# A change to a kernel

A Trainium2 kernel in Tile. Each change is traced through the code before it is run; then its result is given, and at the end why.

## The inputs

From the reference program:

~~~python
kernel_name = 'mk_seq_preln_d2_jaxref_r4_440ab6'
~~~

The reference program's inputs, by name, type and shape:

~~~text
L0_attn_x: float32 [8, 512, 256]
L0_attn_gamma: float32 [256]
L0_attn_beta: float32 [256]
L0_attn_w_qkv: float32 [768, 256]
L0_ffn_w_gate: float32 [704, 256]
L0_ffn_w_up: float32 [704, 256]
L0_ffn_w_down: float32 [256, 704]
L1_attn_Wq: float32 [256, 256]
L1_attn_bq: float32 [256]
L1_attn_Wk: float32 [256, 256]
L1_attn_bk: float32 [256]
L1_attn_Wv: float32 [256, 256]
L1_attn_bv: float32 [256]
L1_attn_Wo: float32 [256, 256]
L1_attn_bo: float32 [256]
L1_ffn_w_gate: int32 [768, 256]
L1_ffn_w_up: int32 [768, 256]
L1_ffn_w_down: int32 [256, 768]
~~~

## The kernel

This version passes the check below. Parts that the changes do not touch are left out, as marked.

~~~python
from contextlib import ExitStack
import numpy as np
import concourse.bass as bass
import concourse.tile as tile
from concourse import mybir
from concourse.masks import make_identity
from concourse._compat import with_exitstack
F32 = mybir.dt.float32
BF16 = mybir.dt.bfloat16
F32R = mybir.dt.float32r
I32 = mybir.dt.int32
U16 = mybir.dt.uint16
AF = mybir.ActivationFunctionType
ALU = mybir.AluOpType
AX = mybir.AxisListType
P = 128
B, S, D = 8, 512, 256
H, HD = 16, 16
HP = 32
NT = S // P
NE = D // P
NC = 4
NB = 3
NX = 6
KF = 96
QS = (0, 0, 0, 1, 1, 2)
KS = (0, 1, 2, 0, 1, 0)
F1, F2 = 704, 768
WIN = 64
NW = S // WIN
EPS = 1e-5
FAR = 1e30
QSCALE = HD ** -0.5
SIXTH_UP = float(np.nextafter(np.float32(1.0 / 6.0), np.float32(1.0)))
DOWN = 1.0 - 2.0**-24
MAGIC = 2.0**22 * (1.0 + 2.0**-7)
STEP = 1.0 / 127.0
EXACT = 2048.0
ONES = float(np.array([0x3F803F80], np.uint32).view(np.float32)[0])
# ... lines 40 to 62 left out
):
    nc = tc.nc
    ctx.enter_context(nc.allow_non_contiguous_dma(reason="biases as columns"))
    const = ctx.enter_context(tc.tile_pool(name="const", bufs=1))
    qk = tc.alloc_tile_pool(name="qk", bufs=1, side="right")
    wp = tc.alloc_tile_pool(name="weights0", bufs=1, side="right")
    xp = ctx.enter_context(tc.tile_pool(name="resid", bufs=1))
    small = ctx.enter_context(tc.tile_pool(name="small", bufs=4))
    ps2 = ctx.enter_context(tc.tile_pool(name="ps2", bufs=3, space=bass.MemoryType.PSUM))
    ps1 = ctx.enter_context(tc.tile_pool(name="ps1", bufs=2, space=bass.MemoryType.PSUM))
    hbm = ctx.enter_context(tc.tile_pool(name="hbm", bufs=3, space=bass.MemoryType.DRAM))
    def psum2(name):
        return ps2.tile([P, 2, 512], F32, tag="pair", name=name)
    def psum1(name):
        return ps1.tile([P, 512], F32, tag="one", name=name)
    X = []
    for b in range(B):
        X.append(xp.tile([P, NT, D], F32, tag=f"x{b}", name=f"x{b}"))
    def load_x(b):
        nc.sync.dma_start(X[b], x[b].rearrange("(t p) e -> p t e", p=P))
    for t in range(NT):
        nc.sync.dma_start(X[0][:, t, :], x[0, t * P : (t + 1) * P, :])
    qkv_raw = wp.tile([P, NE, 3 * D], F32, tag="raw", name="qkv_raw")
# ... lines 86 to 88 left out
    gcol = const.tile([P, NE], F32, tag="gcol", name="gcol")
    bcol = const.tile([P, NE], F32, tag="bcol", name="bcol")
# ... lines 91 to 94 left out
    ident = const.tile([P, P], F32, tag="ident", name="ident")
    make_identity(nc, ident)
    minus_b = const.tile([P, P], BF16, tag="minusb", name="minus_b")
    nc.vector.tensor_scalar(minus_b, ident, -1.0, None, ALU.mult)
    mhalf = const.tile([P, NT], F32, tag="mhalf", name="mhalf")
    nc.gpsimd.memset(mhalf, -0.5)
    def keep(t, pattern, base, mult):
        nc.gpsimd.affine_select(
            out=t, in_=t, compare_op=ALU.is_ge, fill=FAR, base=base,
            pattern=pattern, channel_multiplier=mult,
        )
    def only(t, base, sign):
        shape = list(t.shape)
        nc.gpsimd.affine_select(
            out=t, in_=t, compare_op=ALU.is_ge, fill=0.0, base=base,
            pattern=[[0, n] for n in shape[1:-1]] + [[sign, shape[-1]]],
            channel_multiplier=-sign,
        )
    turn = [0]
    def evacuate(dst, src):
        turn[0] += 1
        if turn[0] % 2:
            nc.scalar.copy(dst, src)
        else:
            nc.vector.tensor_copy(dst, src)
    def row_stats(src, tag, twice=False, pinned=False):
        st = small.tile([P, NT, 6], F32, tag="st", name=f"st_{tag}")
        mv = small.tile([P, NT, 2], F32, tag="mv", name=f"mv_{tag}")
# ... lines 123 to 127 left out
        ve = small.tile([P, NT], F32, tag="ve", name=f"ve_{tag}")
        nc.vector.tensor_scalar(ve, mv[:, :, 1], EPS, None, ALU.add)
        rs = small.tile([P, NT], F32, tag="rs", name=f"rs_{tag}")
# ... lines 131 to 133 left out
        mr = small.tile([P, NT], F32, tag="mr", name=f"mr_{tag}")
        nc.vector.scalar_tensor_tensor(mr, mv[:, :, 0], -1.0, rs, ALU.mult, ALU.mult)
        return rs, mr
    def normalize(dst, src, stats, ts=range(NT)):
        rs, mr = stats
        for t in ts:
            nc.scalar.activation(
                dst[:, t, :], src[:, t, :], AF.Identity,
                bias=mr[:, t : t + 1], scale=rs[:, t : t + 1],
            )
    def transposed(dst, src, tag, cs=range(NE), cols=None, pinned=False):
        for c in cs:
            pt = psum1(f"pt_{tag}_{c}")
            for t in range(NT):
                ins = nc.tensor.transpose(
                    pt[:, t * P : (t + 1) * P], src[:, t, c * P : (c + 1) * P], ident
                )
                if pinned:
                    tc.keep_in_program_order(ins)
            if cols is None:
                evacuate(dst[:, c, :], pt)
            else:
                nc.scalar.activation(
                    dst[:, c, :], pt, AF.Identity, bias=cols[1][:, c : c + 1],
                    scale=cols[0][:, c : c + 1],
                )
    def quantize(pool, dst, src, rows, nb, tag, exact):
        full = [rows, nb, 16]
        def wide(t):
            return t.unsqueeze(2).to_broadcast(full)
        def tmp(what, dt=F32):
            t = pool.tile([P, 1024], dt, tag=what, name=f"{what}_{tag}")
            return t[:rows, : nb * 16]
        def blocks(t):
            return t.rearrange("p (n k) -> p n k", k=16)
        def stat(what):
            t = pool.tile([P, 64], F32, tag=what, name=f"{what}_{tag}")
            return t[:rows, :nb]
# ... lines 172 to 213 left out
        if exact:
# ... lines 215 to 222 left out
            nc.vector.tensor_tensor(mg, mg, xn, ALU.subtract)
        else:
            nc.scalar.activation(mg, xn, AF.Abs, scale=MAGIC)
            yield
            nc.vector.scalar_tensor_tensor(xn, mg, MAGIC, xn, ALU.max, ALU.subtract)
            yield
            nc.vector.scalar_tensor_tensor(xn, mg, MAGIC, xn, ALU.max, ALU.subtract)
        nc.gpsimd.tensor_tensor(dst, blocks(mg) if exact else dst, wide(sc), ALU.mult)
        yield
    PAIRS = ((0, 0), (0, 1), (1, 0))
    def split(pool, hi, lo, src, name):
        n = src.free_size()
        full = pool.tile([P, 512], F32, tag="full", name=f"full_{name}", bufs=1)[:, :n]
        nc.scalar.copy(hi, src)
        nc.scalar.copy(full, src)
        nc.gpsimd.tensor_tensor(lo, full, hi.bitcast(F32), ALU.subtract)
    slow = []
    tail = [[]]
    own = const.tile([P, 8], F32, tag="own", name="own")
    nc.gpsimd.memset(own, 0.0)
# ... lines 243 to 247 left out
    VP = []
    def padded_values(pool, n, engine):
        v = pool.tile([P, NT, H, HP], F32, tag=f"vp{n}", name=f"vp{n}", bufs=1)
        engine.memset(v, 0.0)
        nc.gpsimd.memset(v[:, :, :, HD : HD + 1], 1.0)
        VP[n:] = [v]
    padded_values(const, 0, nc.vector)
    wmask = const.tile([P, P], BF16, tag="wmask", name="wmask")
# ... lines 256 to 259 left out
    wmask0 = const.tile([P, P], BF16, tag="wmask0", name="wmask0")
    nc.gpsimd.tensor_copy(wmask0, wmask)
    keep(wmask0, [[1, P]], -WIN, 0)
    def upper(t):
        return t.bitcast(BF16).rearrange("p t a (h two) -> p t a h two", two=2)[:, :, :, :, 1]
    def pin(ins):
        tc.keep_in_program_order(ins)
    def units_tiles(pool, n, what):
        q = pool.tile([P, 8, S], BF16, tag=f"qq{n}", name=f"qq{n}_{what}", bufs=1)
        k = pool.tile([P, 8, S], BF16, tag=f"kk{n}", name=f"kk{n}_{what}", bufs=1)
        nc.vector.tensor_copy(
            k[KF:].bitcast(F32), own[KF:].unsqueeze(2).to_broadcast([32, 8, S // 2])
        )
        return q, k
    QK = [units_tiles(qk, n, "both") for n in range(2)]
    def attention(home, banded, stats, norm, spin, wq_s, wk_s, wv_s, qcol, kcol, bv_bc, post, filler):
        QQ, KK = [q for q, _ in QK], [k for _, k in QK]
        xT = {}
        def values(b, t2):
            vp = VP[b % 2]
            pv = psum1(f"pv_{b}_{t2}")
            for t in (t2, t2 + 1):
                for e in range(NE):
                    pin(nc.tensor.matmul(
                        pv[:, (t - t2) * D : (t - t2 + 1) * D],
                        lhsT=xT[b][:, e, t * P : (t + 1) * P], rhs=wv_s[:, e, :],
                        start=(e == 0), stop=(e == NE - 1),
                    ))
            for t in (t2, t2 + 1):
                src = pv[:, (t - t2) * D : (t - t2 + 1) * D].rearrange("p (h d) -> p h d", d=HD)
                if bv_bc is None:
                    nc.scalar.copy(vp[:, t, :, 0:HD], src)
                else:
                    nc.vector.tensor_tensor(
                        vp[:, t, :, 0:HD], src,
                        bv_bc.rearrange("p (h d) -> p h d", d=HD), ALU.add,
                    )
        VQ = []
        def shifted(b):
            nc.sync.dma_start(VQ[b % 2][:WIN], VP[b % 2][:WIN])
            nc.sync.dma_start(VQ[b % 2][WIN:, 1:], VP[b % 2][WIN:, : NT - 1])
        def pieces(b, m, w, col, name):
# ... lines 302 to 307 left out
            if home[2]:
                t = home[0].tile(
                    [P, 3, S], BF16, tag=f"{name}p", name=f"{name}p_{b}_{m}", bufs=home[2]
                )
            else:
                t = home[3](f"{name}p_{b}_{m}")
            r = home[0].tile(
                [P, S], F32, tag="rem" if home[2] else "full", name=f"{name}r_{b}_{m}",
                bufs=home[2] or 1,
            )
            if col is None:
                nc.scalar.copy(t[:, 0], pp)
                nc.vector.tensor_tensor(r, pp, t[:, 0], ALU.subtract)
            else:
                nc.scalar.activation(t[:, 0], pp, AF.Identity, bias=col[:, m : m + 1])
                nc.vector.scalar_tensor_tensor(
# ... lines 324 to 326 left out
        IN_HBM = {}
        def store(t, r, name):
            ins = nc.gpsimd.tensor_copy(t[:, 1], r)
            if banded:
                pin(ins)
            nc.gpsimd.tensor_tensor(t[:, 2], r, t[:, 1], ALU.subtract)
            far = hbm.tile([3, HD, 8, S], BF16, tag=name[0], name=f"{name}_hbm{int(banded)}")
            for a in range(3):
                nc.sync.dma_start(far[a].rearrange("d h n -> h d n"), t[:, a])
            return far
        def fetch(dst, slots, far):
            s = 0
            while s < 6:
                e = s + 1
                while e < 6 and slots[e] == slots[e - 1] + 1:
                    e += 1
                nc.sync.dma_start(
                    dst[HD * s : HD * e],
                    far[slots[s] : slots[s] + e - s].rearrange("a d h n -> (a d) h n"),
                )
                s = e
        HALF = {}
        def load_q(u):
            HALF[u, 0] = pieces(*u, wq_s, qcol, "q")
        def load_k(u):
            HALF[u, 1] = pieces(*u, wk_s, kcol, "k")
        def stores(u, i):
            IN_HBM[u, i] = store(*HALF.pop((u, i)), f"{'qk'[i]}{u[0]}_{u[1]}")
        def land(u):
            n = (2 * u[0] + u[1]) % NB
            fetch(QQ[n], QS, IN_HBM.pop((u, 0)))
            fetch(KK[n], KS, IN_HBM.pop((u, 1)))
        def turned(b, c):
            if c == 0:
                xT[b] = home[0].tile(
                    [P, NE, S], F32, tag="yT1", name=f"yT{int(banded)}_{b}", bufs=home[1]
                )
            spin(b, c, xT[b])
        units = [(b, m) for b in range(B) for m in range(2)]
        quads = [(b, m, g) for b, m in units for g in range(2)]
        MX = {}
        def scores(i):
            b, m, g = quads[i]
            n = (2 * b + m) % NB
            q, k = QQ[n], KK[n]
            hs = [4 * g + j for j in range(4)]
            MX[i] = small.tile([P, NT, 3, 4], F32, tag="mx", name=f"mx_{b}_{m}_{g}")
            mx = MX[i][:, :, 0, :]
            def causal(t, js):
                w = (t + 1) * P
                per = 512 // w
                sc = psum2(f"s_{b}_{m}_{g}_{js[0]}_{t}")
                for i0 in range(0, len(js), per):
                    part = js[i0 : i0 + per]
                    bank = sc[:, i0 // per, : len(part) * w]
                    for a, j in enumerate(part):
                        pin(nc.tensor.matmul(
                            bank[:, a * w : (a + 1) * w],
                            lhsT=q[:KF, hs[j], t * P : w], rhs=k[:KF, hs[j], :w],
                            start=(a == 0), stop=False, skip_group_check=True,
                        ))
                    pin(nc.tensor.matmul(
                        bank.rearrange("p (i k) -> p i k", k=w)[:, :, t * P :],
                        lhsT=minus_b, rhs=cmask[:, : len(part), :],
                        start=False, stop=True, skip_group_check=True,
                    ))
                dst = mx[:, t, js[0] : js[0] + len(js)]
                if len(js) <= per:
                    src = sc[:, 0, : len(js) * w].rearrange("p (i k) -> p i k", k=w)
                else:
                    src = sc[:, :, : per * w].rearrange("p a (i k) -> p a i k", k=w)
                    dst = dst.rearrange("p (a i) -> p a i", i=per)
                nc.vector.tensor_reduce(dst, src, AX.X, ALU.max)
            def band(t2):
                sc = psum2(f"s_{b}_{m}_{g}_{t2}")
                for t in (t2, t2 + 1):
                    bank = sc[:, t - t2, :].rearrange("p (j k) -> p j k", k=P)
                    two = ((0, WIN), (WIN, P))
                    for p0, p1 in two:
                        mask = wmask0 if t == p0 == 0 else wmask
                        pin(nc.tensor.matmul(
                            bank[p0:p1], lhsT=minus_b[:, p0:p1],
                            rhs=mask.unsqueeze(1).to_broadcast([P, 4, P]), start=True, stop=False,
                            skip_group_check=True,
                        ))
                    for j in range(4):
                        for p0, p1 in two:
                            q0 = t * P + p0
                            lo = max(0, q0 - WIN)
                            pin(nc.tensor.matmul(
                                bank[p0:p1, j, lo + WIN - q0 :],
                                lhsT=q[:KF, hs[j], q0 : q0 + WIN], rhs=k[:KF, hs[j], lo : q0 + WIN],
                                start=False, stop=(j == 3), skip_group_check=True,
                            ))
                nc.vector.tensor_reduce(
                    mx[:, t2 : t2 + 2, :], sc.rearrange("p t (j k) -> p t j k", k=P), AX.X, ALU.max
                )
            if banded:
                return [lambda t2=t2: band(t2) for t2 in range(0, NT, 2)]
            return [
                lambda t=t, js=list(range(j, j + size)): causal(t, js)
                for t, size in ((3, 2), (2, 2), (1, 4), (0, 4)) for j in range(0, 4, size)
            ]
        def maxima(i):
            mx = MX[i]
            for a in range(2):
                nc.vector.tensor_tensor(
                    mx[:, :, a + 1, :], mx[:, :, a, :], upper(mx)[:, :, a, :], ALU.subtract
                )
        def max_rows(i):
            b, m, g = quads[i]
            pc = upper(MX.pop(i))
            q = QQ[(2 * b + m) % NB]
            pm = psum1(f"pm_{b}_{m}_{g}")
            for t in range(NT):
                pin(nc.tensor.matmul(
                    pm[KF : KF + 12, t * P : (t + 1) * P],
                    lhsT=pc[:, t].rearrange("p a h -> p (a h)"), rhs=minus_b,
                    start=True, stop=True,
                ))
            rows = q[KF : KF + 12, 4 * g : 4 * g + 4]
            if banded:
                nc.scalar.copy(rows[:, 0], pm[KF : KF + 12])
                nc.vector.tensor_copy(rows[:, 1:], rows[:, 0:1].to_broadcast([12, 3, S]))
            else:
                nc.scalar.copy(rows[:, 0:2], pm[KF : KF + 12].unsqueeze(1).to_broadcast([12, 2, S]))
                nc.vector.tensor_copy(rows[:, 2:4], rows[:, 0:2])
        class Outputs:
            def __init__(self, i):
                b, m, g = self.at = quads[i]
                self.n = (2 * b + m) % NB
                self.c = 2 * m + g
                self.hs = [4 * g + j for j in range(4)]
                self.ex = {}
                self.o = None
            def tiles(self):
                if banded:
                    return [lambda j=j: self.band([j, j + 1]) for j in (0, 2)]
                return [
                    lambda t=t, js=list(range(j, j + size)): self.causal(t, js)
                    for t, size in ((0, 2), (1, 2), (2, 4), (3, 4)) for j in range(0, 4, size)
                ]
            def causal(self, t, js):
                b, m, g = self.at
                q, k = QQ[self.n], KK[self.n]
                w = S - t * P
                per = 512 // w
                sc = psum2(f"t_{b}_{self.c}_{js[0]}_{t}")
                for i0 in range(0, len(js), per):
                    part = js[i0 : i0 + per]
                    bank = sc[:, i0 // per, : len(part) * w]
                    for a, j in enumerate(part):
                        pin(nc.tensor.matmul(
                            bank[:, a * w : (a + 1) * w],
                            lhsT=k[: KF + 12, self.hs[j], t * P : (t + 1) * P],
                            rhs=q[: KF + 12, self.hs[j], t * P : S],
                            start=(a == 0), stop=(a == len(part) - 1), skip_group_check=True,
                        ))
                ex = home[0].tile(
                    [P, 2, 512], F32, tag="ex", name=f"ex_{b}_{self.c}_{js[0]}_{t}", bufs=NX
                )
                banks = (len(js) + per - 1) // per
                used = min(per, len(js)) * w
                nc.scalar.activation(
                    ex[:, :banks, :used], sc[:, :banks, :used], AF.Exp, scale=QSCALE
                )
                if per * w == 512:
                    diag = ex.rearrange("p a (i k) -> p (a i) k", k=w)[:, : len(js), :P]
                else:
                    diag = ex[:, :banks, :P]
                only(diag, 0, 1)
                for a, j in enumerate(js):
                    self.ex[t, j] = ex[:, a // per, (a % per) * w : (a % per + 1) * w]
            def band(self, js):
                b, m, g = self.at
                q, k = QQ[self.n], KK[self.n]
                sc = psum2(f"t_{b}_{self.c}_{js[0]}")
                for a, j in enumerate(js):
                    h = self.hs[j]
                    pin(nc.tensor.matmul(
                        sc[WIN:, a, :WIN], lhsT=k[: KF + 12, h, :WIN], rhs=q[: KF + 12, h, :WIN],
                        start=True, stop=True, skip_group_check=True,
                    ))
                    for n in range(NW):
                        k0, p0 = n * WIN, n % 2 * WIN
                        hi = min(S, k0 + 2 * WIN)
                        pin(nc.tensor.matmul(
                            sc[p0 : p0 + WIN, a, k0:hi], lhsT=k[: KF + 12, h, k0 : k0 + WIN],
                            rhs=q[: KF + 12, h, k0:hi], start=True, stop=True,
                            skip_group_check=True,
                        ))
                ex = home[0].tile(
                    [P, 2, S], F32, tag="ex", name=f"ex_{b}_{self.c}_{js[0]}", bufs=NX
                )
                nc.scalar.activation(ex, sc, AF.Exp, scale=QSCALE)
                by = ex.rearrange("p a (n two x) -> p (a n) two x", two=2, x=WIN)
                only(by[:WIN, :, 0, :], 0, 1)
                only(by[WIN:, :, 1, :], 0, 1)
                only(by[:WIN, :, 1, :], -1, -1)
                only(by[WIN:, :, 0, :], -1, -1)
                nc.gpsimd.memset(ex[WIN:, :, :WIN], 0.0)
                for a, j in enumerate(js):
                    self.ex[j] = ex[:, a, :]
            def sums(self, ts):
                b, m, g = self.at
                c = self.c
                vp = VP[b % 2]
                if self.o is None:
                    self.o = psum1(f"po_{b}_{c}")
                for t in ts:
                    for j in range(4):
                        pin(nc.tensor.matmul(
                            self.o[HP * j : HP * (j + 1), t * P :],
                            lhsT=vp[:, t, 4 * c + j, :], rhs=self.ex[t, j],
                            start=(t == 0), stop=(t == NT - 1),
                        ))
            def banded_sums(self):
                b, m, g = self.at
                self.o = psum1(f"po_{b}_{self.c}")
                for n in range(NW):
                    for j in range(4):
                        pin(nc.tensor.matmul(
                            self.o[HP * j : HP * (j + 1), n * WIN : (n + 1) * WIN],
                            lhsT=(VP if n % 2 else VQ)[b % 2][:, n // 2, 4 * self.c + j, :],
                            rhs=self.ex[j][:, n * WIN : (n + 1) * WIN], start=True, stop=True,
                        ))
            def copy(self):
                b, m, g = self.at
                self.oT = home[0].tile([P, S], F32, tag="oT", name=f"oT_{b}_{self.c}", bufs=2)
                nc.scalar.copy(self.oT, self.o)
            def finish(self):
                b, m, g = self.at
                c = self.c
                pt = psum1(f"pot_{b}_{c}")
                for t in range(NT):
                    pin(nc.tensor.transpose(
                        pt[:, t * P : (t + 1) * P], self.oT[:, t * P : (t + 1) * P], ident
                    ))
                ptv = pt.rearrange("p (t j d) -> p t j d", t=NT, j=4)
                rz = small.tile([P, NT, 4], F32, tag="rz", name=f"rz_{b}_{c}")
                nc.vector.reciprocal(rz, ptv[:, :, :, HD])
                post(b, c, ptv[:, :, :, 0:HD], rz.unsqueeze(3).to_broadcast([P, NT, 4, HD]))
        count = [0]
        def step():
            count[0] += 1
            if filler is not None and count[0] % 10 in (0, 3, 6):
                next(filler, None)
        def opening():
            norm(0)
            yield
            for c in range(NE):
                turned(0, c)
                yield
            for u in units[:2]:
# ... lines 581 to 587 left out
                if u[1] == 0:
                    values(0, 0)
                    values(0, 2)
                    yield
            if banded:
                for s in scores(0):
                    s()
# ... lines 595 to 598 left out
        def body():
            q, k = units_tiles(home[0], 2, int(banded))
            QQ.append(q)
            KK.append(k)
            padded_values(home[0], 1, nc.gpsimd)
            if banded:
                for n in range(2):
                    v = home[0].tile([P, NT, H, HP], F32, tag=f"vq{n}", name=f"vq{n}", bufs=1)
                    nc.gpsimd.memset(v[WIN:, 0], 0.0)
                    VQ.append(v)
                shifted(0)
            norm(1)
            for i in range(1 if banded else 0, 2):
                for s in scores(i):
                    s()
                maxima(i)
            max_rows(0)
            for c in range(NE):
                turned(1, c)
            load_q(units[2])
            stores(units[2], 0)
            load_k(units[2])
            stores(units[2], 1)
            land(units[2])
            last = None
            for i in range(len(quads) + 1):
                ts, ss, cur = [], [], None
                if i < len(quads):
                    cur = Outputs(i)
                    ts = cur.tiles()
                    if i + 2 < len(quads):
                        ss = scores(i + 2)
                c, r = i // 4, i % 4
                nT = 2 if banded else 6
                side = {p: [] for p in range(nT)}
                def at(p, fn):
                    side[p].append(fn)
                p1, p2, p3 = (0, 1, 0) if banded else (1, 2, 3)
                f1, f2, f3 = (0, 1, 1) if banded else (0, nT - 2, nT - 1)
                if last is not None and not banded:
                    at(p1, lambda: last.sums((2, 3)))
                    at(p1, lambda: last.copy())
                if last is not None:
                    at(p2, lambda: last.finish())
                if r == 0 and c + 1 < B:
                    at(f2 if banded else f1, lambda: values(c + 1, 0))
                if r == (2 if banded else 0) and c + 1 < B:
                    at(f1 if banded else f2, lambda: values(c + 1, 2))
                    if banded:
                        at(f1, lambda: shifted(c + 1))
                if r == 2 and c + 2 < B:
                    at(f1, lambda: turned(c + 2, 0))
                    at(f3, lambda: turned(c + 2, 1))
                if r == 0 and c + 2 < B:
                    at(f3, lambda: stats(c + 2))
                if r == 1 and c + 2 < B:
                    for t in range(NT):
                        at(t % nT, lambda t=t: norm(c + 2, [t]))
                if r % 2 and i // 2 + 3 < len(units):
                    at(f1, lambda: load_q(units[i // 2 + 3]))
                    at(f2, lambda: load_k(units[i // 2 + 3]))
                    at(f3, lambda: stores(units[i // 2 + 3], 0))
                if tail[0]:
                    for p, fn in tail[0].pop(0):
                        at(p, fn)
                if last is not None and banded:
                    at(p1, lambda: last.banded_sums())
                if i + 1 < len(quads):
                    at(p3, lambda: max_rows(i + 1))
                if last is not None and banded:
                    at(p1, lambda: last.copy())
                if cur and not banded:
                    at(f3, lambda: cur.sums((0, 1)))
                if slow:
                    at(f2, slow.pop(0))
                if r % 2 == 0 and i and i // 2 + 2 < len(units):
                    at(p1, lambda: stores(units[i // 2 + 2], 1))
                    at(f2, lambda: land(units[i // 2 + 2]))
                for p in range(max(len(ts), nT if last else 0)):
                    if p < len(ss):
                        ss[p]()
                        step()
                    if p < len(ts):
                        ts[p]()
                        step()
                    for fn in side[p]:
                        fn()
                if ss:
                    maxima(i + 2)
                last = cur
            for group in tail[0]:
                for p, fn in group:
                    fn()
        return opening, body
    wg1 = wp.tile([P, NE, F1], F32, tag="wg1", name="wg1")
    wu1 = wp.tile([P, NE, F1], F32, tag="wu1", name="wu1")
    NH = (F1 + P - 1) // P
    wd1 = wp.tile([P, NH, D], F32, tag="wd1", name="wd1")
    nc.gpsimd.memset(wd1[F1 % P :, NH - 1, :], 0.0)
    def hidden(k):
        return min(P, F1 - k * P)
    def quantized_weights(pool):
        R = 88
        for w, dst, nm in ((w_gate, wg1, "g"), (w_up, wu1, "u")):
            for half in range(2):
                raw = pool.tile([P, 1024], F32, tag="raw", name=f"raw_{nm}{half}", bufs=2)
                rv = raw[:R].rearrange("p (c e) -> p c e", c=4)
                nc.sync.dma_start(
                    rv, w[half * 352 : (half + 1) * 352, :].rearrange("(c p) e -> p c e", p=R)
                )
                blocks = raw[:R].rearrange("p (n k) -> p n k", k=16)
                yield from quantize(pool, blocks, blocks, R, 64, f"w{nm}{half}", True)
                yield
                yield
                for e in range(NE):
                    pt = psum1(f"pw_{nm}_{half}_{e}")
                    for i in range(4):
# ... lines 716 to 718 left out
                        ))
                    nc.scalar.copy(dst[:, e, half * 352 : (half + 1) * 352], pt[:, :352])
                    yield
        for o in range(NE):
            raw = pool.tile([P, 1024], F32, tag="raw", name=f"raw_d{o}", bufs=2)
            nc.sync.dma_start(raw[:, :F1], w_down[o * P : (o + 1) * P, :])
            blocks = raw[:, :F1].rearrange("p (n k) -> p n k", k=16)
            yield from quantize(pool, blocks, blocks, P, F1 // 16, f"wd{o}", True)
            yield
            yield
            for k0, k1 in ((0, 3), (3, NH)):
# ... lines 730 to 735 left out
                for k in range(k0, k1):
                    n = hidden(k)
                    nc.scalar.copy(
                        wd1[:n, k, o * P : (o + 1) * P], pt[:n, (k - k0) * P : (k - k0 + 1) * P]
                    )
                yield
    YT = {}
    def normed(pool, tag, b):
        if tag == "raw":
            y = pool.tile([P, 1024], F32, tag="raw", name=f"fy_{b}", bufs=2)
            y = y.rearrange("p (t e) -> p t e", t=NT)
        else:
            y = pool.tile([P, NT, D], F32, tag=tag, name=f"fy_{b}", bufs=1)
        normalize(y, X[b], row_stats(X[b], f"f{b}"))
        return y
    def quantized(pool, y, b, home):
# ... lines 752 to 754 left out
        if b:
            yT = [
                home.tile([P, NE, S], F32R, tag=f"yT{i}", name=f"fyT{i}_{b}") for i in range(2)
            ]
        else:
            yT = wp.tile([P, NE, S], F32, tag="fyT", name="fyT_0")
        for c in range(NE):
# ... lines 762 to 768 left out
            if b:
                split(pool, yT[0][:, c, :], yT[1][:, c, :], pt, f"f{b}_{c}")
            else:
                nc.scalar.copy(yT[:, c, :], pt)
            if c == 0:
                yield
        YT[b] = yT
    def before_ffn(pool):
# ... lines 777 to 782 left out
        high = HALVES["pool"] = tc.alloc_tile_pool(name="halves", bufs=1, side="right")
        for t, nm, homes in (
            (wg1, "wg", (high, high)), (wu1, "wu", (high, high)), (YT[0], "y", (wp, wp)),
        ):
            tags = (f"{nm}h", f"{nm}l") if nm != "y" else ("wg1", "wu1")
            hi, lo = HALVES[nm] = [
                h.tile(list(t.shape), F32R, tag=tag, name=f"{nm}_{tag}") for h, tag in zip(homes, tags)
            ]
            for e in range(NE):
                nc.scalar.copy(hi[:, e], t[:, e])
                nc.gpsimd.tensor_tensor(lo[:, e], t[:, e], hi[:, e].bitcast(F32), ALU.subtract)
                yield
        YT[0] = HALVES["y"]
    HALVES = {}
    wqp = tc.alloc_tile_pool(name="wquant", bufs=1, side="right")
    with tc.tile_pool(name="attn0", bufs=2) as ap:
        cmask = ap.tile([P, 4, P], BF16, tag="cmask", name="cmask", bufs=1)
# ... lines 800 to 802 left out
        Y = {}
        ready0 = {}
        def stats0(b):
            ready0[b] = row_stats(X[b], f"a{b}", twice=True, pinned=True)
        def norm0(b, ts=range(NT)):
            if b not in ready0:
                stats0(b)
            if 0 in ts:
                Y[b] = ap.tile([P, NT, D], F32, tag="y", name=f"y_{b}", bufs=1)
            normalize(Y[b], X[b], ready0[b], ts)
        def spin0(b, c, dst):
            transposed(dst, Y[b], f"a{b}", [c], (gcol, bcol), True)
        def post0(b, c, o, rz):
            tmp = ap.tile([P, NT, 4, HD], F32, tag="on", name=f"on_{b}_{c}")
            nc.vector.tensor_tensor(tmp, o, rz, ALU.mult)
            xs = X[b][:, :, c * 64 : (c + 1) * 64]
            nc.gpsimd.tensor_tensor(xs, xs, tmp.rearrange("p t j d -> p t (j d)"), ALU.add)
# ... lines 820 to 823 left out
        for _ in opening0():
            pass
        body0()
        for _ in fill:
            pass
    late = ctx.enter_context(tc.tile_pool(name="late", bufs=1))
    raw1 = late.tile([P, 3, NE, D], F32, tag="raw1", name="raw1")
    for i, w in enumerate((wq, wk, wv)):
        nc.sync.dma_start(raw1[:, i], w.rearrange("(c p) f -> p c f", p=P))
    wo1 = late.tile([P, NE, D], F32, tag="wo1", name="wo1")
    nc.sync.dma_start(wo1, wo.rearrange("(c p) f -> p c f", p=P))
    bv_bc = const.tile([P, D], F32, tag="bvb", name="bv_bc")
    nc.sync.dma_start(bv_bc, bv.partition_broadcast(P))
    bo_bc = const.tile([P, D], F32, tag="bob", name="bo_bc")
    nc.sync.dma_start(bo_bc, bo.partition_broadcast(P))
    cols = []
    for v, nm in ((bq, "qcol1"), (bk, "kcol1")):
        t = const.tile([P, 2], F32, tag=nm, name=nm)
        nc.sync.dma_start(t, v.rearrange("(m p) -> p m", p=P))
        cols.append(t)
    qcol1, kcol1 = cols
    home1 = [None, 1, 2, None]
    O = {}
    Y = {}
    ready1 = {}
    def stats1(b):
        ready1[b] = row_stats(X[b], f"c{b}", pinned=True)
    def norm1(b, ts=range(NT)):
        if b not in ready1:
            stats1(b)
        if 0 in ts:
            Y[b] = home1[0].tile([P, NT, D], F32, tag="y", name=f"by_{b}", bufs=1)
        normalize(Y[b], X[b], ready1[b], ts)
        def biased(t):
            nc.gpsimd.tensor_tensor(X[b][:, t, :], X[b][:, t, :], bo_bc, ALU.add)
        for t in ts:
            slow.append(lambda t=t: biased(t))
    def spin1(b, c, dst):
        transposed(dst, Y[b], f"c{b}", [c], None, True)
    def post1(b, c, o, rz):
        if c == 0:
            O[b] = home1[0].tile([P, NT, D], F32, tag="O", name=f"O_{b}")
        nc.vector.tensor_tensor(
            O[b][:, :, c * 64 : (c + 1) * 64].rearrange("p t (j d) -> p t j d", d=HD),
            o, rz, ALU.mult,
        )
        if c < NC - 1:
            return
        oT = home1[0].tile([P, NE, S], F32, tag="OT", name=f"OT_{b}", bufs=1)
        def out_rows(t2):
            pp = psum1(f"pp_{b}_{t2}")
            for t in (t2, t2 + 1):
                for e in range(NE):
                    tc.keep_in_program_order(nc.tensor.matmul(
                        pp[:, (t - t2) * D : (t - t2 + 1) * D],
                        lhsT=oT[:, e, t * P : (t + 1) * P], rhs=wo1[:, e, :],
                        start=(e == 0), stop=(e == NE - 1),
                    ))
            xs = X[b][:, t2 : t2 + 2, :].rearrange("p t e -> p (t e)")
            nc.vector.tensor_tensor(xs, xs, pp, ALU.add)
        tail[0].append([])
        tail[0].append([
            (0, lambda: transposed(oT, O[b], f"o{b}", [0], None, True)),
            (1, lambda: transposed(oT, O[b], f"o{b}", [1], None, True)),
        ])
        tail[0].append([])
        tail[0].append([(0, lambda: out_rows(0)), (1, lambda: out_rows(2))])
    opening1, body1 = attention(
        home1, True, stats1, norm1, spin1, raw1[:, 0], raw1[:, 1], raw1[:, 2], qcol1, kcol1, bv_bc,
        post1, None,
    )
    with tc.tile_pool(name="ffn0", bufs=2) as fp:
        both = []
        def in_turn(name):
            if not both:
                t = wp.tile([P, 2, 3, S], BF16, tag="wd1", name=f"{name}_kp")
                both.extend(t[:, i] for i in range(2))
            return both.pop(0)
        home1[:] = fp, 2, 0, in_turn
        W2 = {}
        most = late.tile([P, 4], F32, tag="most", name="most")
        ones = late.tile([P, 1], F32, tag="ones", name="ones")
        nc.gpsimd.memset(ones, 1.0)
        beyond = late.tile([1, 1], I32, tag="beyond", name="beyond")
        def late_weights():
            for w, nm in ((w_gate2_t, "wg2"), (w_up2_t, "wu2"), (w_down2_t, "wd2")):
                a = w.shape[0] // P
                flat = wp.tile([P, 6 * D], I32, tag="wd1", name=f"{nm}_i")
# ... lines 912 to 915 left out
                t = late.tile([P, 6 * D], F32R, tag=nm, name=f"{nm}_r")
# ... lines 917 to 919 left out
                tc.keep_in_program_order(nc.vector.tensor_reduce(
                    most[:, len(W2) - 1 : len(W2)], t.bitcast(F32), AX.X, ALU.max,
                    apply_absolute_value=True,
                ))
                yield
            nc.vector.tensor_reduce(most[:, 3:4], most[:, 0:3], AX.X, ALU.max)
            nc.vector.tensor_scalar(most[:, 3:4], most[:, 3:4], EXACT, None, ALU.is_gt)
            pt = psum1("beyond")
            nc.tensor.matmul(pt[:1, :1], lhsT=most[:, 3:4], rhs=ones, start=True, stop=True)
            nc.scalar.copy(beyond, pt[:1, :1])
            yield
        def prepare(b):
            y = normed(fp, "y", b)
            yield
            yield from quantized(fp, y, b, fp)
        HID = {}
        wd_halves = [
            wp.tile([P, NH, D], F32R, tag="raw", name="wd_high"),
            fp.tile([P, NH, D], F32R, tag="wdl", name="wd_low", bufs=1),
        ]
        nc.scalar.copy(wd_halves[0], wd1)
        nc.gpsimd.tensor_tensor(
            wd_halves[1], wd1, wd_halves[0].bitcast(F32), ALU.subtract
        )
        rows = [fp.tile([P, NH * P], F32, tag=f"h{i}", name=f"h{i}", bufs=1) for i in range(4)]
        for h in rows:
            nc.gpsimd.memset(h[:, F1:], 0.0)
        def gated(b, t, half):
# ... lines 948 to 960 left out
            sg = fp.tile([P, 352], F32, tag="silu", name=f"sl_{b}_{t}_{half}")
            nc.scalar.activation(sg, gu[:, 0, :352], AF.Silu)
            nc.vector.tensor_tensor(HID[b, t][:, f], sg, gu[:, 1, :352], ALU.mult)
        HT = {}
        def turn_rows(b, t):
            h = HID.pop((b, t))
            hT = HT[b, t] = [
                fp.tile([P, NH, P], F32R, tag=f"hT{i}", name=f"hT{i}_{b}_{t}", bufs=1)
# ... lines 969 to 975 left out
            flat = [x.rearrange("p k t -> p (k t)") for x in hT]
            nc.scalar.copy(flat[0], pt[:, : NH * P])
            nc.vector.tensor_tensor(
                flat[1], pt[:, : NH * P], flat[0].bitcast(F32), ALU.subtract
            )
        def down(b, t):
            hT = HT.pop((b, t))
            pd = psum1(f"pd_{b}_{t}")
            for l, r in PAIRS:
                for k in range(NH):
                    nc.tensor.matmul(
                        pd[:, :D], lhsT=hT[l][:, k, :], rhs=wd_halves[r][:, k, :],
                        start=(l == r == k == 0), stop=(l == 1 and k == NH - 1),
                    )
            nc.vector.tensor_tensor(X[b][:, t, :], X[b][:, t, :], pd[:, :D], ALU.add)
        tiles = [(b, t) for b in range(B) for t in range(NT)]
        quant, ahead, lw, opening = {}, iter(()), late_weights(), opening1()
        for n in range(len(tiles) + 3):
            if n >= 3:
                turn_rows(*tiles[n - 3])
            if n < len(tiles):
                b, t = tiles[n]
                if n == 0:
                    ahead = prepare(1)
                    for _ in range(3):
                        next(ahead)
                elif t == NT - 1 and b + 2 < B:
                    ahead = prepare(b + 2)
                gated(b, t, 0)
# ... lines 1005 to 1009 left out
            if n >= 3:
                down(*tiles[n - 3])
            if 1 <= n <= len(tiles):
                for _ in quant.pop(n - 1):
                    pass
                next(ahead, None)
            if n >= 6:
                next(lw, None)
            if n >= len(tiles) - 5:
                next(opening, None)
                next(opening, None)
        for _ in opening:
# ... lines 1022 to 1024 left out
    with tc.tile_pool(name="attn1", bufs=2) as ap:
        home1[:] = ap, 1, 2, None
        body1()
    qk.release()
    NH2 = F2 // P
    with tc.tile_pool(name="ffn1", bufs=2) as fp:
        def halves(hi, lo, src, engine):
            nc.scalar.copy(hi, src)
            engine.tensor_tensor(lo, src, hi.bitcast(F32), ALU.subtract)
        def pair(what, shape, b):
            return [
                fp.tile(shape, F32R, tag=f"{what}{i}", name=f"{what}{i}_{b}") for i in range(2)
            ]
        YT1 = {}
        def inputs(b):
            y = fp.tile([P, NT, D], F32, tag="y", name=f"gy_{b}")
# ... lines 1041 to 1051 left out
        def down(b, hT, t):
            pd = psum1(f"gpd_{b}_{t}")
            for k in range(NH2):
                for r in range(2):
                    nc.tensor.matmul(
                        pd[:, :D], lhsT=hT[r][:, k, t * P : (t + 1) * P],
                        rhs=W2["wd2"][:, k, :], start=(k == r == 0),
                        stop=(k == NH2 - 1 and r == 1),
                    )
            if t % 2 == 0:
                o2[0] = fp.tile([P, 2, D], F32, tag="o", name=f"go_{b}_{t}", bufs=3)
# ... lines 1063 to 1070 left out
        for _ in inputs(0):
            pass
        for b in range(B):
            yT = YT1.pop(b)
            ahead = inputs(b + 1) if b + 1 < B else iter(())
            hT = pair("hT", [P, NH2, S], b)
            for k in range(NH2):
                gu = psum2(f"ggu_{b}_{k}")
                for i, w in enumerate((W2["wg2"], W2["wu2"])):
                    for e in range(NE):
                        for r in range(2):
# ... lines 1082 to 1084 left out
                            )
                if k and downs:
                    down(*downs.pop(0))
                if k in (1, 4, 5):
                    next(ahead, None)
                sg = fp.tile([P, 512], F32, tag="silu", name=f"gsl_{b}_{k}")
                nc.scalar.activation(sg, gu[:, 0, :], AF.Silu, scale=STEP)
                h = fp.tile([P, 512], F32, tag="h", name=f"gh_{b}_{k}", bufs=3)
# ... lines 1093 to 1097 left out
    with tc.If(nc.values_load(beyond[:1, :1], min_val=0, max_val=P) != 0):
        with tc.tile_pool(name="over", bufs=1) as op:
            W3 = {}
            for w, nm in ((w_gate2_t, "wg3"), (w_up2_t, "wu3"), (w_down2_t, "wd3")):
                a = w.shape[0] // P
                flat = op.tile([P, 6 * D], I32, tag=f"{nm}i", name=f"{nm}_i")
# ... lines 1104 to 1106 left out
                t = op.tile([P, 6 * D], F32, tag=nm, name=nm)
                nc.vector.tensor_scalar(t, flat, STEP, None, ALU.mult)
                W3[nm] = t.rearrange("p (c f) -> p c f", c=a)
            for b in range(B):
                y = op.tile([P, NT, D], F32, tag="y", name=f"oy_{b}")
                normalize(y, X[b], row_stats(X[b], f"o{b}"))
                yT = op.tile([P, NE, S], F32, tag="yT", name=f"oyT_{b}")
                transposed(yT, y, f"o{b}")
                hT = op.tile([P, NH2, S], F32, tag="hT", name=f"ohT_{b}")
                for k in range(NH2):
# ... lines 1117 to 1123 left out
                    sg = op.tile([P, 512], F32, tag="silu", name=f"osl_{b}_{k}")
                    nc.scalar.activation(sg, gu[:, 0, :], AF.Silu)
                    nc.vector.tensor_tensor(hT[:, k, :], sg, gu[:, 1, :], ALU.mult)
                for t in range(NT):
# ... lines 1128 to 1133 left out
                    o = op.tile([P, D], F32, tag="o", name=f"oo_{b}_{t}")
                    nc.vector.tensor_tensor(o, X[b][:, t, :], pd[:, :D], ALU.add)
                    nc.sync.dma_start(out[b, t * P : (t + 1) * P, :], o)
_INS = [
    ("L0_attn_x", False), ("L0_attn_gamma", False), ("L0_attn_beta", False),
    ("L0_attn_w_qkv", True), ("L0_ffn_w_gate", False), ("L0_ffn_w_up", False),
    ("L0_ffn_w_down", False), ("L1_attn_Wq", False), ("L1_attn_bq", False),
    ("L1_attn_Wk", False), ("L1_attn_bk", False), ("L1_attn_Wv", False),
    ("L1_attn_bv", False), ("L1_attn_Wo", False), ("L1_attn_bo", False),
    ("L1_ffn_w_gate", True), ("L1_ffn_w_up", True), ("L1_ffn_w_down", True),
]
def kernel(**inputs):
# ... lines 1146 to 1152 left out
    for name, flip in _INS:
        a = _np.asarray(inputs[name])
        a = _np.ascontiguousarray(a.T if flip else a)
        arrays[f"in_{name}_dram"] = a
        args.append(
            nc.dram_tensor(
# ... lines 1159 to 1161 left out
    args.append(
        nc.dram_tensor("out_0_dram", (B, S, D), _mybir.dt.float32, kind="ExternalOutput").ap()
# ... lines 1164 to 1169 left out
~~~

## The check

Each version is built for the chip and then run in the instruction-level simulator with its race detector on. The run must end, and the outputs must be finite and agree with the reference within bounds. A version can fail by a data race, a semaphore race, a deadlock, NaN or inf, wrong values, a read of memory that it has not written, or a refusal by the build. The simulator fills memory that was never written with NaN and refuses most reads of bytes that still belong to an earlier tile. Tile gives a tile its slot at its first write; tiles of one tag take their slots in the order in which the code first writes them, while other ready work may be reordered; a deadlock over slots is found when the kernel is built.

## Change 1, to the kernel above

~~~diff
--- before.py
+++ after.py
@@ -516,7 +516,7 @@
                             skip_group_check=True,
                         ))
                 ex = home[0].tile(
-                    [P, 2, S], F32, tag="ex", name=f"ex_{b}_{self.c}_{js[0]}", bufs=NX
+                    [P, 2, S], F32, tag="ex", name=f"ex_{b}_{self.c}_{js[0]}", bufs=5
                 )
                 nc.scalar.activation(ex, sc, AF.Exp, scale=QSCALE)
                 by = ex.rearrange("p a (n two x) -> p (a n) two x", two=2, x=WIN)
@@ -620,8 +620,8 @@
             load_k(units[2])
             stores(units[2], 1)
             land(units[2])
-            last = None
-            for i in range(len(quads) + 1):
+            last = trail = None
+            for i in range(len(quads) + (2 if banded else 1)):
                 ts, ss, cur = [], [], None
                 if i < len(quads):
                     cur = Outputs(i)
@@ -633,13 +633,16 @@
                 side = {p: [] for p in range(nT)}
                 def at(p, fn):
                     side[p].append(fn)
-                p1, p2, p3 = (0, 1, 0) if banded else (1, 2, 3)
+                p1, p2, p3 = (1, 0, 0) if banded else (1, 2, 3)
                 f1, f2, f3 = (0, 1, 1) if banded else (0, nT - 2, nT - 1)
-                if last is not None and not banded:
-                    at(p1, lambda: last.sums((2, 3)))
+                if banded and i + 1 < len(quads):
+                    at(p3, lambda: max_rows(i + 1))
+                if last is not None:
+                    at(p1, lambda: last.banded_sums() if banded else last.sums((2, 3)))
                     at(p1, lambda: last.copy())
-                if last is not None:
-                    at(p2, lambda: last.finish())
+                done = trail if banded else last
+                if done is not None:
+                    at(p2, lambda: done.finish())
                 if r == 0 and c + 1 < B:
                     at(f2 if banded else f1, lambda: values(c + 1, 0))
                 if r == (2 if banded else 0) and c + 1 < B:
@@ -651,9 +654,9 @@
                     at(f3, lambda: turned(c + 2, 1))
                 if r == 0 and c + 2 < B:
                     at(f3, lambda: stats(c + 2))
-                if r == 1 and c + 2 < B:
+                if r == 1 and c + 2 < B and not banded:
                     for t in range(NT):
-                        at(t % nT, lambda t=t: norm(c + 2, [t]))
+                        at(t, lambda t=t: norm(c + 2, [t]))
                 if r % 2 and i // 2 + 3 < len(units):
                     at(f1, lambda: load_q(units[i // 2 + 3]))
                     at(f2, lambda: load_k(units[i // 2 + 3]))
@@ -661,20 +664,19 @@
                 if tail[0]:
                     for p, fn in tail[0].pop(0):
                         at(p, fn)
-                if last is not None and banded:
-                    at(p1, lambda: last.banded_sums())
-                if i + 1 < len(quads):
+                if i + 1 < len(quads) and not banded:
                     at(p3, lambda: max_rows(i + 1))
-                if last is not None and banded:
-                    at(p1, lambda: last.copy())
                 if cur and not banded:
                     at(f3, lambda: cur.sums((0, 1)))
+                if r == 1 and c + 2 < B and banded:
+                    for t in range(NT):
+                        at(t // 2, lambda t=t: norm(c + 2, [t]))
                 if slow:
                     at(f2, slow.pop(0))
                 if r % 2 == 0 and i and i // 2 + 2 < len(units):
                     at(p1, lambda: stores(units[i // 2 + 2], 1))
                     at(f2, lambda: land(units[i // 2 + 2]))
-                for p in range(max(len(ts), nT if last else 0)):
+                for p in range(max(len(ts), nT if last or done else 0)):
                     if p < len(ss):
                         ss[p]()
                         step()
@@ -685,7 +687,7 @@
                         fn()
                 if ss:
                     maxima(i + 2)
-                last = cur
+                last, trail = cur, last
             for group in tail[0]:
                 for p, fn in group:
                     fn()
@@ -869,7 +871,7 @@
         )
         if c < NC - 1:
             return
-        oT = home1[0].tile([P, NE, S], F32, tag="OT", name=f"OT_{b}", bufs=1)
+        oT = home1[0].tile([P, NE, S], F32, tag="OT", name=f"OT_{b}")
         def out_rows(t2):
             pp = psum1(f"pp_{b}_{t2}")
             for t in (t2, t2 + 1):
@@ -881,13 +883,16 @@
                     ))
             xs = X[b][:, t2 : t2 + 2, :].rearrange("p t e -> p (t e)")
             nc.vector.tensor_tensor(xs, xs, pp, ALU.add)
-        tail[0].append([])
-        tail[0].append([
-            (0, lambda: transposed(oT, O[b], f"o{b}", [0], None, True)),
-            (1, lambda: transposed(oT, O[b], f"o{b}", [1], None, True)),
-        ])
-        tail[0].append([])
-        tail[0].append([(0, lambda: out_rows(0)), (1, lambda: out_rows(2))])
+        for group in (
+            [], [],
+            [
+                (0, lambda: transposed(oT, O[b], f"o{b}", [0], None, True)),
+                (0, lambda: transposed(oT, O[b], f"o{b}", [1], None, True)),
+                (1, lambda: out_rows(0)),
+            ],
+            [(1, lambda: out_rows(2))],
+        ):
+            tail[0].append(group)
     opening1, body1 = attention(
         home1, True, stats1, norm1, spin1, raw1[:, 0], raw1[:, 1], raw1[:, 2], qcol1, kcol1, bv_bc,
         post1, None,
~~~

### Trace

1. Hunks in order.
 - `Outputs.band`: tag "ex" in layer 1 goes from `bufs=NX` (6) to 5.
 - `body`: new name `trail`; a banded trip range of `len(quads) + 2`.
 - Places: banded `p1, p2, p3` goes from (0, 1, 0) to (1, 0, 0). `max_rows` heads its list. `banded_sums` and `copy` become adjacent. `finish` runs on `done = trail`. PSUM tag "one" and SBUF tag "oT" are touched.
 - Banded `norm` is appended later, at `t // 2`; unbanded at `t`.
 - The inner range tests `last or done`; the trip ends with `last, trail = cur, last`.
 - `post1`: "OT" takes the pool default of 2 buffers, and the tail groups are re-spaced.

2. Layer 0 also runs `body`. With `banded` false, `done` is `last`; the list order is still sums, copy, finish; `max_rows` is still appended before `cur.sums`; and `at(t, ...)` equals `t % 6` for t 0..3. The conditional inside the lambda parses as one expression choosing between the two calls. Layer 0 issues what it did before. `post0` adds nothing to `tail` in the printed lines.

3. Late binding: do the lambdas see the wrong `last`, `done` or `c`? They run in the inner `for fn in side[p]` of the same trip, before `last, trail = cur, last`. The tail lambdas close over one `post1` call's own `b` and `oT`. The right objects are called.

4. First and last trips. There are 16 units, so 32 quads.
 - i=0: `last` and `done` are None, and `len(ts)` is 2.
 - i=1: sums and copy of 0 at place 1; no finish.
 - i=2: finish of 0 at place 0, sums of 1 at place 1.
 - i=32: `ts` is empty, `last` is 31 and `trail` is 30; the range is 2. Finish 30, then sums and copy of 31.
 - i=33: `last` is None and `done` is 31; `nT if last or done` gives 2, and finish 31 runs.
 Here c=8 and the guards on `c + 1`, `c + 2`, `i + 1` and units all fail. Every quad is summed, copied and finished once.

5. "ex" with 5 buffers: can the slots lock? Trip i writes numbers 2i and 2i+1, both before `side[1]` runs sums of i-1. Number 2i needs 2i-5, from quad i-3, last read by sums in trip i-2. Number 2i+1 needs 2i-4, from quad i-2, last read in trip i-1. Four are live at the peak, so each wait points to earlier code. For i=10: number 21 needs number 16 of quad 8, read in trip 9.

6. "oT" with `bufs=2`: copy of quad i-1 in trip i needs the slot of quad i-3, read by `finish` in trip i-1. At place 0 of trip i, finish reads quad i-2, which was copied in trip i-1. Two tiles suffice, and the writer precedes the reader: the `nc.scalar.copy(self.oT, self.o)` of the previous trip.

7. PSUM tag "one" has two slots. Does a tile's release rest on a later tile of that tag? `po` is released by `copy`, which now follows its sums directly and needs only an earlier finish. `pm` is released by the scalar copy in `max_rows`. `pot` is released by the reciprocal and by `post1`'s multiply into O. `pp` is released by the add to X. Each release depends only on code before it, so no ring of waits is formed by the printed lines. Bank orders between PE and the copies are tracked by Tile.

8. Sums now sit at place 1, beside `values(c + 1, 0)`. That call overwrites `VP[(c+1) % 2]`, which batch c-1 used. The last reader is sums of quad 4c-1 in trip 4c, r=0. In `side[1]` the sums are appended before `values`, so the write comes after the read in program order and Tile adds the wait. For c=4: sums of 15 in trip 16, then values(5, 0). `shifted(c + 1)` comes at r=2, after `values(c + 1, 2)` in the same list; VQ's old readers ended at r=0.

9. `stores(..., 1)` moves with p1 to place 1, where `land` also sits (f2=1). Does land pop a missing `IN_HBM` key? The line `at(p1, ... stores` precedes `at(f2, ... land`, so the store runs first. Trip 2: unit 3, whose HALF came from load_k in trip 1. Scores of unit 3 are first needed in trip 4, as scores(6). The slot (3 % 3 = 0) held unit 0, whose last scores tiles were quad 1 in trip 1. Fetch writes rows 0..95, apart from the rows `max_rows` writes from 96.

10. `max_rows(i + 1)` heads `side[0]`. MX[i+1] was finished by `maxima(i + 2)` of trip i-1, and MX[1] by the prelude's range(1, 2). It was already at place 0, so `band` of quad i+1 in trip i+1 still finds its rows.

11. Norm. At r=1, `t // 2` gives places 0, 0, 1, 1. Only t=0 allocates Y, and it is first. Y has one buffer; the old Y[c+1] was last read by `turned` at r=2 of batch c-1. `turned(c + 2, 0)` comes at the next r=2, after all four rows. The stats come at r=0. Does `biased` change X before norm reads it? `slow.append` follows `normalize`, and popping happens while a later trip's lists are built; the add is thus after the read in code. Total entries: 8 + 6·4 = 32, one popped per trip from trip 0, so none is left over and the queue does not run dry early. The rows of an add are those of its own t.

12. Tail timing. Finish of quad 4b+3 runs in trip 4b+5 and appends four groups; they pop at 4b+6, +7, +8 and +9. At 4b+8: both transposes at place 0, then out_rows(0) at place 1. At 4b+9: out_rows(2). The next batch's finish also runs in trip 4b+9, after the pop, so the list is empty then and no group slips behind another. Both halves `c` of oT are written before the first reader.

13. O, with 2 buffers: O[b] is written in trips 4b+2..4b+5 and read in 4b+8. O[b+2] starts at 4b+10. The slot is free by then. "OT" is written at 4b+8 and last read at 4b+9; the next write is 4b+12.

14. End: batch 6's out_rows(2) pops at trip 33, and finish 31 then appends four groups. The trailing `for group in tail[0]` runs transposes, out_rows(0) and out_rows(2) in order, inside the `attn1` pool. X[7] gets its projection before ffn1 reads it.

15. Space in `attn1`: ex loses one tile of 2·512·4 = 4096 bytes per partition; OT gains 2·512·4 = 4096. The net is zero. `opening` is partly left out, but it runs with ffn0's pool and no printed line there builds `Outputs`; nothing is assumed about the rest.

16. Operands: no instruction form is new; matmul, copies and reciprocal keep their engines and shapes. The swap of scalar and vector in `evacuate` may shift by parity; the Trainium skill's PSUM page lets both engines read PSUM.

17. Weighing: no fault was found. The riskiest new access is `values(c + 1, 0)` against sums at the same place, closed by the earlier `at(p1, ... banded_sums()`. Next is the two-trip `oT` life, closed by `bufs=2` and finish at place 0. A slot cycle from unseen scheduling is the remaining doubt. The version is expected to pass.

Verdict before the run: it passes the check (chance of passing: 87 in 100).

### Result

The version passed the check.

## Why change 1 passed

A near version deadlocked:

~~~text
DeadlockException: Deadlock detected!
Tile O_5_12372 (needed by I-12373, InstTensorTensor from kernel.py::868) is waiting for a slot of tag 'O' of pool 'attn1' (bufs=2); all of that tag's slots are held by O_3_10906, O_4_11630.
Tile pq_7_0_12559 (needed by I-12560, InstMatmult from kernel.py::304) is waiting for a slot of tag 'one' of pool 'ps1' (bufs=2); all of that tag's slots are held by pot_5_0_12365, pot_5_1_12551.
If the tiles on a line above must be live at the same time, raise bufs= for their tag or give some of them another tag.
  line 1170, in kernel: with _tile.TileContext(nc) as tc:
~~~

From that version to this one:

~~~diff
--- before.py
+++ after.py
@@ -517,5 +517,5 @@
                         ))
                 ex = home[0].tile(
-                    [P, 2, S], F32, tag="ex", name=f"ex_{b}_{self.c}_{js[0]}", bufs=NX
+                    [P, 2, S], F32, tag="ex", name=f"ex_{b}_{self.c}_{js[0]}", bufs=5
                 )
                 nc.scalar.activation(ex, sc, AF.Exp, scale=QSCALE)
@@ -872,5 +872,5 @@
         if c < NC - 1:
             return
-        oT = home1[0].tile([P, NE, S], F32, tag="OT", name=f"OT_{b}", bufs=1)
+        oT = home1[0].tile([P, NE, S], F32, tag="OT", name=f"OT_{b}")
         def out_rows(t2):
             pp = psum1(f"pp_{b}_{t2}")
@@ -891,5 +891,5 @@
                 (1, lambda: out_rows(0)),
             ],
-            [], [(1, lambda: out_rows(2))],
+            [(1, lambda: out_rows(2))],
         ):
             tail[0].append(group)
~~~

The place most easily broken is the drain of `tail[0]`, now that `finish` runs a trip later. Finish of quad 4b+3 falls in trip 4b+5; with four groups the pops fall in trips 4b+6 to 4b+9. The next batch's append comes in trip 4b+9, after that trip's `tail[0].pop(0)`, so the list is empty again. The transposes read O[b] in trip 4b+8, and O[b+2] is first written in 4b+10, so two "O" slots suffice.

The near version's extra `[]` made five groups per four trips, so each batch slipped one trip: transposes in 8+5b against O[b+2] in 4b+10. For b=3 that is trip 23 against trip 22. In trip 22 the multiply from pot_5_0 waits for a slot held by O_3 and O_4. In trip 23 `last`'s predecessor, quad 21, brings pot_5_1, which takes the other "one" slot. `load_q` of unit 14, pq_7_0, stands before the transposes in `side[0]` and finds no slot, so the transposes that would free O_3 never come. The message names exactly these tiles.

The rule, from the code and the message: a list that gains more groups per batch than the batch has trips drifts behind its buffers. The changes to "ex" and "OT" trade 4096 bytes per partition each way; the message names neither tag.

On a chip. No chip run of this version is shown, and a pass in the simulator leaves that open.

The trace in hindsight. The forecast was right. Step 12 decided it, with step 13: pops in 4b+6 to 4b+9, list empty at the next append, O[b] read in 4b+8 and O[b+2] begun in 4b+10. All recount correctly. Step 17 ranked `values(c + 1, 0)` as the riskiest access, while the near version broke in the tail that steps 12 and 13 had closed. Step 7's absence of a ring for "one" holds only together with step 13, since the multiply that releases `pot` needs an "O" slot. The pass settles step 17's doubt about a slot cycle for this build. Step 15 left the hidden part of `opening` open without resting the verdict on it.

To carry over. When a change delays the step that appends to a queue of deferred work, or alters its groups, compare groups appended with pops per batch, then check each deferred last read against the trip in which that buffer's slot is wanted again, and against the PSUM slots held meanwhile.
